# A change to a kernel

A Trainium2 kernel in raw Bass. Each change is traced through the code before it is run; then its result is given, and at the end why.

## The inputs

From the reference program:

~~~python
kernel_name = 'mk_conv_attn_hybrid_d2_conv_nchw256_r4_ddac19'
~~~

The reference program's inputs, by name, type and shape:

~~~text
x: float32 [4, 64, 56, 56]
L0_conv_w1c: float32 [32, 64]
L0_conv_b1c: float32 [32]
L0_conv_w2c: float32 [32, 64]
L0_conv_b2c: float32 [32]
L0_conv_w3c: float32 [64, 64]
L0_conv_b3c: float32 [64]
L0_conv_bn1_g: float32 [32]
L0_conv_bn1_b: float32 [32]
L0_conv_bn1_m: float32 [32]
L0_conv_bn1_v: float32 [32]
L0_conv_cw1: float32 [32, 32]
L0_conv_bn2_g: float32 [32]
L0_conv_bn2_b: float32 [32]
L0_conv_bn2_m: float32 [32]
L0_conv_bn2_v: float32 [32]
L0_conv_cw2: float32 [8, 32]
L0_conv_cw2_b: float32 [8]
L1_attn_att_w: float32 [192]
L1_attn_z_w: float32 [64, 128]
L1_attn_z_b: float32 [64]
L1_attn_r_w: float32 [64, 128]
L1_attn_r_b: float32 [64]
L1_attn_f_w: float32 [64, 128]
L1_attn_f_b: float32 [64]
L1_ffn_Wg: float32 [64, 8]
L1_ffn_bg: float32 [8]
L1_ffn_W1: float32 [8, 64, 256]
L1_ffn_b1: float32 [8, 256]
L1_ffn_W2: float32 [8, 256, 64]
L1_ffn_b2: float32 [8, 64]
~~~

## The kernel

This version passes the check below. Parts that the changes do not touch are left out, as marked.

~~~python
from contextlib import ExitStack
import numpy as np
import concourse.bass as bass
from concourse import mybir
F32 = mybir.dt.float32
F16 = mybir.dt.float16
ALU = mybir.AluOpType
ACT = mybir.ActivationFunctionType
AX = mybir.AxisListType
B, C, H, W = 4, 64, 56, 56
PIX = H * W
PAIRS = B // 2
# ... lines 13 to 18 left out
CH = ROWS * W
NCH = H // ROWS
# ... lines 21 to 30 left out
    at, out = 0, {}
# ... lines 32 to 42 left out
def conv_prepare(nc, x, consts, tok_c, cst, tok, x1, x2p, x3st, x3_dram, x3_sent):
    with ExitStack() as ctx:
        def sb(name, shape, dt=F32):
            return ctx.enter_context(nc.sbuf_tensor(name, shape, dt))
        def sem(name):
            return ctx.enter_context(nc.semaphore(name))
# ... lines 49 to 54 left out
        var = sb("cp_var", [128, PAIRS])
# ... lines 56 to 60 left out
        psx = ctx.enter_context(nc.psum_tensor("cp_psx", [128, 2, 4, BANK], F32))
# ... lines 62 to 80 left out
        def mat(name, i=0, n=128):
            a = CONV_COLS[name][0] + i * n
            return cst[:, a:a + n]
# ... lines 84 to 106 left out
                def link(ins):
                    n[0] += 1
                    ins.then_inc(dve, 1)
                    v.wait_ge(dve, n[0])
# ... lines 111 to 200 left out
def conv_main(nc, x, cst, front, win, x3_dram, x3_sent, conv_out, tres_in, last_in, early_added):
    with ExitStack() as ctx:
# ... lines 203 to 206 left out
        def sem(name):
            return ctx.enter_context(nc.semaphore(name))
        QCH = CH // NQ
        EXT = QCH // 2
        ND, RING = 3, 18
        diff = sb("cm_diff", [128, ND, NQ, CH])
        hid = sb("cm_hid", [128, 2, B, CH])
        lg = sb("cm_lg", [128, RING, CH])
# ... lines 215 to 254 left out
        def mat(name, n=128):
            a = CONV_COLS[name][0]
            return cst[:, a:a + n]
# ... lines 258 to 521 left out
TT = 128
NT = -(-PIX // TT)
LAST = PIX - (NT - 1) * TT
GROUP = 4
NG = -(-NT // GROUP)
E, HID = 8, 256
HT = E * HID // 128
EP = E // 2
# ... lines 530 to 536 left out
TVEC = {n: i for i, n in enumerate(["keep", "one", "wa", "wb", "wc", "bz", "br", "bf"])}
# ... lines 538 to 541 left out
def columns_of(k):
    return slice(k * CH, (k + 1) * CH) if isinstance(k, int) else bass.ds(k * CH, CH)
def tile_tokens(n):
    return TT if n < NT - 1 else LAST
def group_tiles(g):
    return range(GROUP * g, min(NT, GROUP * (g + 1)))
def attention(nc, tok, tres, xa, xhat, xT, xs, vh, vl, wa, attn, early_added, last_in, t1_dram, in_t, rden_dram):
    with ExitStack() as ctx:
# ... lines 550 to 553 left out
        def sem(name):
            return ctx.enter_context(nc.semaphore(name))
# ... lines 556 to 561 left out
        DP, DN = 16, CH // 16
# ... lines 563 to 571 left out
        halves = sb("at_halves", [DP, 2, DN])
        den = sb("at_den", [DP, DN])
        var = sb("at_var", [128, PAIRS, 2 * NT])
# ... lines 575 to 577 left out
        sq = flat[:, 0:NT * 128].rearrange("p (n c) -> p n c", c=128)
        hi = [attn[:, B - PAIRS + t, :].bitcast(F16)[:, 0:PIX] for t in range(PAIRS)]
        lo = [attn[:, B - PAIRS + t, :].bitcast(F16)[:, PIX:2 * PIX] for t in range(PAIRS)]
# ... lines 581 to 593 left out
        var_done = sem("at_var_done")
# ... lines 595 to 598 left out
        back_out = sem("at_back_out")
        hi_done = sem("at_hi_done")
        ready = sem("at_ready")
        chain = sem("at_chain")
        split = sem("at_split")
# ... lines 604 to 617 left out
        exp_done = sem("at_exp_done")
        sum_done = sem("at_sum_done")
# ... lines 620 to 626 left out
        def mat(name, i=0, n=128):
            a = TOK_COLS[name][0] + i * n
            return tok[:, a:a + n]
# ... lines 630 to 650 left out
        def back_bank(t, g):
            if t == 0:
                return ps_a if g % 2 else ps_m[:, RB - 1, :]
            return ps_s[:, 1, g % 2, :]
        def sum_rows(m):
            return slice(64, 128) if m % 2 == 0 else slice(0, 64)
        def group_rows(g):
            return tile_tokens(group_tiles(g)[-1])
# ... lines 659 to 663 left out
        with nc.Block() as block:
# ... lines 665 to 670 left out
                def stack(t):
                    sp.wait_ge(stored[t], 16)
                    sp.wait_ge(split, NG + t)
                    for i in range(2):
                        part = slice(64 * i, 64 * i + 64)
                        sp.dma_start(xs[0:64, 2 * t + i, :], hi[t][part, :]).then_inc(spread[2 * t + i], 16)
                        sp.dma_start(xs[64:128, 2 * t + i, :], lo[t][part, :]).then_inc(spread[2 * t + i], 16)
# ... lines 678 to 858 left out
            def _(act):
# ... lines 860 to 909 left out
                def first_half(t):
                    act.wait_ge(back_out, (t + 1) * NG)
                    act.activation(hi[t], xhat[:, t, :], ACT.Identity, bias=vec("one"),
                                   scale=vec("keep")).then_inc(hi_done, 1)
# ... lines 914 to 923 left out
            def _(v):
                n = [0]
                def link(ins):
                    n[0] += 1
                    ins.then_inc(chain, 1)
                    v.wait_ge(chain, n[0])
# ... lines 930 to 936 left out
                def by_row(tile, g):
                    tiles = group_tiles(g)
                    return tile[0:group_rows(g), tiles[0]:tiles[-1] + 1, :].rearrange("p n (i c) -> p (n i) c", i=2)
                def add(t):
# ... lines 941 to 954 left out
                def lower(g):
                    at = group_columns(g)
                    v.wait_ge(hi_done, g + 1)
                    v.scalar_tensor_tensor(out=lo[0][:, at], in0=back_bank(0, g)[:, 0:at.stop - at.start],
                                           scalar=vec("keep"), in1=hi[0][:, at], op0=ALU.mult,
                                           op1=ALU.subtract).then_inc(split, 1)
                def second_half(t):
                    v.wait_ge(hi_done, NG + t)
                    v.scalar_tensor_tensor(out=lo[t], in0=xhat[:, t, :], scalar=vec("keep"), in1=hi[t],
                                           op0=ALU.mult, op1=ALU.subtract).then_inc(split, 1)
# ... lines 965 to 974 left out
                for i in range(2):
                    part = slice(64 * i, 64 * i + 64)
# ... lines 977 to 980 left out
                for i in range(2):
                    part = slice(64 * i, 64 * i + 64)
                    v.tensor_copy(proj[part, i, 63:64], vec("wa")[part])
# ... lines 984 to 1002 left out
                def invert(n):
# ... lines 1004 to 1006 left out
                    v.reciprocal(den[:, :], den[:, :]).then_inc(inverted, 1)
                def body(b, q, i, par):
                    step = (b, q) if isinstance(q, int) else None
                    for e in range(RO):
                        if b < B:
                            v.wait_ge(rough_done, i * RO + e + 1)
                            v.tensor_reduce(mpart[:, e // NCH, e % NCH:e % NCH + 1], ps_m[0:NORM, e % RB, 0:CH],
                                            AX.X, ALU.max).then_inc(rough_max, 1)
# ... lines 1015 to 1027 left out
                    if b < B:
                        v.wait_ge(rough_max, i * RO + RO)
                        v.tensor_reduce(mtop[:, :], mpart[:, :, :], AX.X, ALU.max).then_inc(top_done, 1)
# ... lines 1031 to 1040 left out
def gates_and_experts(nc, tok, ffn_c, wa, xhat, xT, attn, tres, in_t, t1_dram, out):
    with ExitStack() as ctx:
        def sb(name, shape, dt=F32):
            return ctx.enter_context(nc.sbuf_tensor(name, shape, dt))
        def sem(name):
            return ctx.enter_context(nc.semaphore(name))
        R = NT * 2
        NHB = 8
# ... lines 1049 to 1056 stand in the diff
        wt = sb("wt", [128, PAIRS, PIX], F16)
        hb = sb("ge_hb", [128, 2])
        var = sb("ge_var", [128, R])
        rstd = sb("ge_rstd", [128, R])
        mhalf = sb("ge_mhalf", [128, R])
        lg = sb("ge_lg", [128, R, E])
        eq = sb("ge_eq", [128, R, E])
        one1 = sb("ge_one1", [128, R, E])
        best = sb("ge_best", [128, 4, R])
        hid = sb("ge_hid", [128, NHB, CH])
        wide = sb("ge_wide", [128, CH])
        part = sb("ge_part", [128, EP, CH])
# ... lines 1069 to 1083 stand in the diff
            return hidden_banks(b, k)[j % len(hidden_banks(b, k))]
        def back_bank(t, g):
            return ps[:, 4] if t == 0 else ps_n[:, 0]
# ... lines 1087 to 1091 left out
        tanh_done = sem("ge_tanh_done")
        used = sem("ge_used")
        dve = sem("ge_dve")
        wt_zero = sem("ge_wt_zero")
# ... lines 1096 to 1099 left out
        var_done = sem("ge_var_done")
        rstd_done = sem("ge_rstd_done")
        normed = sem("ge_normed")
        back = sem("ge_back")
        back_out = sem("ge_back_out")
        hi_done = sem("ge_hi_done")
        split = sem("ge_split")
# ... lines 1107 to 1113 stand in the diff
        w_out = sem("ge_w_out")
        h_done = sem("ge_h_done")
# ... lines 1116 to 1119 left out
        part_done = sem("ge_part_done")
        sum_done = sem("ge_sum_done")
        total_done = sem("ge_total_done")
        res_done = sem("ge_res_done")
        sent = sem("ge_sent")
        def mat(name, i=0, n=128):
            cols, tile = (FFN_COLS, ffn) if name in FFN_COLS else (TOK_COLS, tok)
            a = cols[name][0] + i * n
            return tile[:, a:a + n]
        def vec(name):
            a = TOK_COLS["tvec"][0] + TVEC[name]
            return tok[:, a:a + 1]
        def group_rows(g):
            return tile_tokens(group_tiles(g)[-1])
        def rows_of(g):
            return slice(2 * GROUP * g, min(R, 2 * GROUP * (g + 1)))
        def tokens_of(g):
            tiles = group_tiles(g)
            return tiles[0] * TT, sum(tile_tokens(n) for n in tiles)
# ... lines 1139 to 1147 stand in the diff
                        k = pair * 2 + i
                        body(b, k, b * NCH + k, (b, pair * 2 + i - 1))
        with nc.Block() as block:
            @block.sync
# ... lines 1152 to 1164 stand in the diff
                                 tres[64 * i:64 * i + 64, b // 2, columns_of(k)]).then_inc(sent, 16)
                units(sp, body)
                sp.wait_ge(sent, 16 * UNITS)
            @block.tensor
# ... lines 1169 to 1179 stand in the diff
                def gate_sums(n):
                    (t, k), j = divmod(n // 3, NCH), n % 3
                    pe.wait_ge(input_done, n + 1)
# ... lines 1183 to 1189 stand in the diff
                def turn(t, g):
                    at, n = tokens_of(g)
                    pe.wait_ge(used, t * NCH + min(NCH, -(-(at + n) // CH)))
# ... lines 1193 to 1199 stand in the diff
                                        tres[:, t, n * TT:n * TT + w], mat("centre"), start=True, stop=True)
# ... lines 1201 to 1207 stand in the diff
                        ins = pe.transpose(back_bank(t, g)[:, (n % GROUP) * TT:(n % GROUP) * TT + w],
                                           xT[0:w, t, n, :], mat("ident")[0:w, 0:w])
                    ins.then_inc(back, 1)
                def logits(t, g):
                    pe.wait_ge(back_out, t * NG + g + 1)
# ... lines 1213 to 1219 left out
                def turn_weights(t, g):
                    pe.wait_ge(w_done, t + 1)
                    if g >= 2:
                        pe.wait_ge(w_out, t * NG + g - 1)
                    for n in group_tiles(g):
                        w = tile_tokens(n)
                        ins = pe.transpose(ps_n[0:16, g % 2, n % GROUP * TT:n % GROUP * TT + w],
# ... lines 1227 to 1258 stand in the diff
                    ep = j // HP2
                    n, a, h = order(ep)[j % HP2]
                    if j % HP2 == 0 and (before or ep >= 2):
                        pe.wait_ge(part_done, u * EP + ep - 1)
                    pe.wait_ge(gelu_done, u * HT + j + 1)
                    ins = pe.matmul(ps_o[64 * a:64 * a + 64, ep % 2, 0:CH], mat("w2", n, C), hid[:, j % NHB, :],
                                    start=(h == 0), stop=(h == 1), tile_position=(0, 64 * a))
# ... lines 1266 to 1271 stand in the diff
                    pe.matmul(ps_w[:, 0:CH], spread16[:, s * 128:(s + 1) * 128], wt[:, b // 2, columns_of(k)],
                              start=True, stop=True).then_inc(wide_done, 1)
                def body(b, k, u, before):
# ... lines 1275 to 1281 stand in the diff
                        for h, w in enumerate((w1h, w1l)):
# ... lines 1283 to 1292 stand in the diff
                        for j in group:
# ... lines 1294 to 1303 left out
                        if HP2 + 2 in group and before:
# ... lines 1305 to 1311 stand in the diff
                    pe.matmul(ps_t[64 * i:64 * i + 64, 0:CH], mat("fold", 0, C), total[:, 1, :], start=True,
# ... lines 1313 to 1319 stand in the diff
                    outer(j, UNITS - 1, True)
                fold(B - 1, UNITS - 1)
            @block.scalar
            def _(act):
# ... lines 1324 to 1332 stand in the diff
                    tiles = group_tiles(g)
                    w = group_rows(g)
                    here = slice(tiles[0], tiles[-1] + 1)
                    bank = ps_n[0:w, g % 2, 0:128 * len(tiles)]
                    act.wait_ge(turned, t * NG + g + 1)
                    act.copy(xT[0:w, t, here, :].rearrange("p n c -> p (n c)"), bank)
                    act.activation(sq[t][0:w, here, :].rearrange("p n c -> p (n c)"), bank,
                                   ACT.Square).then_inc(turned_out, 1)
                def turn_back_out(t, g):
# ... lines 1342 to 1387 stand in the diff
                    for j in range(HT):
                        n = order(j // HP2)[j % HP2][0]
                        act.wait_ge(h_done, u * HT + j + 1)
                        if before or j >= NHB:
                            act.wait_ge(o_done, u * EP + j // HP2 - 1)
# ... lines 1393 to 1400 stand in the diff
                n_dve = [0]
                def link(ins):
                    n_dve[0] += 1
                    ins.then_inc(dve, 1)
                    v.wait_ge(dve, n_dve[0])
# ... lines 1406 to 1412 stand in the diff
                    link(v.scalar_tensor_tensor(out=f, in0=f, scalar=1.0, in1=z, op0=ALU.add, op1=ALU.mult))
                    link(v.tensor_tensor(r, r, f, ALU.add))
                    v.scalar_tensor_tensor(out=tres[:, t, at], in0=r, scalar=0.5, in1=tres[:, t, at],
                                           op0=ALU.mult, op1=ALU.add).then_inc(used, 1)
                def by_row(tile, g):
                    tiles = group_tiles(g)
                    return tile[0:group_rows(g), tiles[0]:tiles[-1] + 1, :].rearrange("p n (i c) -> p (n i) c", i=2)
                def variance(t, g):
                    w = group_rows(g)
                    v.wait_ge(turned_out, t * NG + g + 1)
                    link(v.tensor_reduce(var[0:w, rows_of(g)], by_row(sq[t], g), AX.X, ALU.add))
                    v.tensor_scalar(var[0:w, rows_of(g)], var[0:w, rows_of(g)], 1.0 / C, EPS, ALU.mult,
                                    ALU.add).then_inc(var_done, 1)
                def normalize(t, g):
                    at = by_row(xT[:, t, :, :], g)
# ... lines 1428 to 1436 stand in the diff
                        p = TT if a == 0 else LAST
                        bg = mat("bg", 0, 2 * E)[0:p].unsqueeze(1).broadcast_to([p, w - a, 2 * E])
                        ins = v.tensor_tensor(lg[0:p, 2 * a:2 * w, :].rearrange("p (n i) e -> p n (i e)", i=2),
                                              logit_bank(t)[0:p, 16 * a:16 * w].rearrange("p (n c) -> p n c", c=16),
                                              bg, ALU.add)
# ... lines 1442 to 1466 stand in the diff
                def weights_out(t, g):
                    at, n = tokens_of(g)
                    v.wait_ge(w_half, t * NG + g + 1)
                    v.tensor_tensor(wt[32:48, t, at:at + n], ps_n[0:16, g % 2, 0:n], wt[0:16, t, at:at + n],
                                    ALU.subtract).then_inc(w_out, 1)
# ... lines 1472 to 1517 stand in the diff
                        if before or ep >= 1:
                            v.wait_ge(part_done, u * EP + ep)
                        v.tensor_copy(wide[:, :], ps_w[:, 0:CH]).then_inc(wide_out, 1)
                        v.wait_ge(o_done, u * EP + ep + 1)
                        v.wait_ge(wide_out, u * EP + ep + 1)
                        if ep == 1 and before:
                            residual(*before, u - 1)
                        if before:
                            v.wait_ge(sum_done, u * 3)
# ... lines 1527 to 1534 stand in the diff
                    v.wait_ge(total_done, u + 1)
                    v.tensor_tensor(at, at, ps_t[64 * i:64 * i + 64, 0:CH], ALU.add).then_inc(res_done, 1)
# ... lines 1537 to 1539 left out
            def _(pool):
                def root(t, g):
                    w = group_rows(g)
# ... lines 1543 to 1578 stand in the diff
    tok = np.zeros((128, TOK_N), f)
# ... lines 1580 to 1582 left out
        at = cols[name][0] + i * a.shape[1]
# ... lines 1584 to 1621 left out
    v[:, TVEC["wa"]] = np.tile(a[:C], 2)
# ... lines 1623 to 1628 left out
def build(nc, x, conv_c, tok_c, ffn_c, out):
# ... lines 1630 to 1633 left out
    with ExitStack() as whole:
# ... lines 1635 to 1641 left out
        wa = sb("wa", [128, 3 * C])
# ... lines 1643 to 1655 left out
        xhat = second_window(win)
        with nc.sbuf_tensor("attn", [128, B, PIX], F32) as attn:
# ... lines 1658 to 1666 left out
        at = CONV_COLS[name][0] + i * a.shape[1]
# ... lines 1668 to 1723 left out
~~~

## The check

Each version is built for the chip and then run in the instruction-level simulator with its race detector on. The run must end, and the outputs must be finite and agree with the reference within bounds. A version can fail by a data race, a semaphore race, a deadlock, NaN or inf, wrong values, a read of memory that it has not written, or a refusal by the build. The simulator fills memory that was never written with NaN and refuses most reads of bytes that still belong to an earlier tile.

## Change 1, to the kernel above

~~~diff
--- before.py
+++ after.py
@@ -1049,8 +1049,11 @@
         NB = PAIRS * NCH
         UNITS = B * NCH
         HP2 = HT // EP
-        WIDE_AT = 5
-        TURN_D, BACK_D = 2, 5
+        HALF = 4 * GROUP * TT
+        EARLY, SECOND_AT, WIDE_AT = 2, 6, 12
+        PLAIN = NCH + EARLY
+        TURN_D, BACK_D = 3, 6
+        FRONT = NG + BACK_D + 1
         ffn = sb("ffn", [128, FFN_N])
         w1h = sb("w1h", [128, E * HID], F16)
         w1l = sb("w1l", [128, E * HID], F16)
@@ -1069,15 +1072,27 @@
         total = sb("ge_total", [128, 2, CH])
         spread16 = sb("ge_spread16", [128, 2 * EP * 128], F16)
         ps = ctx.enter_context(nc.psum_tensor("ge_ps", [128, 8, BANK], F32))
-        g3 = hid[:, 0:6, :].rearrange("p (g j) n -> p g j n", j=3)
         own = [attn[:, 2 * t:2 * t + 2, :].rearrange("p b n -> p (b n)") for t in range(PAIRS)]
+        spent = own[0][:, PIX:PIX + 6 * CH].rearrange("p (j n) -> p j n", n=CH)
         sq = [own[t][:, 0:NT * 128].rearrange("p (n c) -> p n c", c=128) for t in range(PAIRS)]
         own16 = [own[t].bitcast(F16).rearrange("p (b n) -> p b n", b=4) for t in range(PAIRS)]
         hi = [own16[t][:, 2, :] for t in range(PAIRS)]
         lo = [own16[t][:, 3, :] for t in range(PAIRS)]
         ps_o, ps_w, ps_t, ps_n = ps[:, 2:4], ps[:, 4], ps[:, 5], ps[:, 6:8]
         def narrow(b, k):
-            return b == 0 and k < WIDE_AT
+            return b < 2 and b * NCH + k < WIDE_AT
+        def gate_tile(t, k, j):
+            if t == 0:
+                return hid[:, 3 * (k % 2) + j, :]
+            if k == 0:
+                return part[:, j, :]
+            if k == 1:
+                return total[:, j - 1, :] if j else part[:, EP - 1, :]
+            return spent[:, 3 * (k % 2) + j, :]
+        def gate_bank(n):
+            return ps[:, n % 4] if n < 3 * PLAIN else ps_n[:, n % 2]
+        def cut(p):
+            return slice(0, HALF) if p == 0 else slice(HALF, PIX)
         def hidden_banks(b, k):
             return (0, 1) if narrow(b, k) else (0, 1, 6, 7)
         def hidden_bank(b, k, j):
@@ -1107,7 +1122,7 @@
         stacked = [sem(f"ge_stacked{t}") for t in range(PAIRS)]
         logits_done = sem("ge_logits_done")
         diff_done = sem("ge_diff_done")
-        exp_done = sem("ge_exp_done")
+        share_done = sem("ge_share_done")
         w_done = sem("ge_w_done")
         w_turned = sem("ge_w_turned")
         w_half = sem("ge_w_half")
@@ -1139,9 +1154,9 @@
         def order(ep):
             return [((2 * ep + a) * 2 + h, a, h) for h in range(2) for a in range(2)]
         def units(eng, body):
-            for k in range(NCH):
-                body(0, k, k, (0, k - 1) if k else None)
-            for b in range(1, B):
+            for u in range(2 * NCH):
+                body(*divmod(u, NCH), u, divmod(u - 1, NCH) if u else None)
+            for b in range(2, B):
                 body(b, 0, b * NCH, (b - 1, NCH - 1))
                 with eng.Fori(0, NCH // 2) as pair:
                     for i in (1, 2):
@@ -1152,13 +1167,19 @@
             def _(sp):
                 sp.dma_start(ffn[:, :], ffn_c).then_inc(ffn_in, 16)
                 sp.dma_start(tres[:, 1, :], t1_dram[1]).then_inc(in_t[1], 16)
-                for t in range(PAIRS):
-                    sp.wait_ge(split, t + 1)
+                def stack(t, p):
+                    sp.wait_ge(split, t * NG + (4 if p == 0 else NG))
+                    at = cut(p)
                     for i in range(2):
                         part_i = slice(64 * i, 64 * i + 64)
-                        sp.dma_start(own16[t][0:64, i, :], hi[t][part_i, :]).then_inc(stacked[t], 16)
-                        sp.dma_start(own16[t][64:128, i, :], lo[t][part_i, :]).then_inc(stacked[t], 16)
+                        sp.dma_start(own16[t][0:64, i, at], hi[t][part_i, at]).then_inc(stacked[t], 16)
+                        sp.dma_start(own16[t][64:128, i, at], lo[t][part_i, at]).then_inc(stacked[t], 16)
+                for p in range(2):
+                    stack(0, p)
                 def body(b, k, u, before):
+                    if (b, k) == (1, NCH - 1):
+                        for p in range(2):
+                            stack(1, p)
                     sp.wait_ge(res_done, u + 1)
                     i = b % 2
                     sp.dma_start(bass.AP(tensor=out.tensor, offset=b * C * PIX + k * CH, ap=[[PIX, C], [1, CH]]),
@@ -1169,11 +1190,15 @@
             def _(pe):
                 def gate_input(n):
                     (t, k), j = divmod(n // 3, NCH), n % 3
-                    if n >= 4:
+                    if n >= 3 * PLAIN + 2:
+                        pe.wait_ge(tanh_done, n - 1)
+                    elif n == 3 * PLAIN:
+                        pe.wait_ge(w_out, NG)
+                    elif n >= 4 and n < 3 * PLAIN:
                         pe.wait_ge(tanh_done, n - 3)
                     for i in range(2):
                         part = slice(64 * i, 64 * i + 64)
-                        ins = pe.matmul(ps[part, n % 4, 0:CH], mat("wx", 2 * j + i, C)[part, :],
+                        ins = pe.matmul(gate_bank(n)[part, 0:CH], mat("wx", 2 * j + i, C)[part, :],
                                         xhat[part, t, columns_of(k)], start=True, stop=False,
                                         tile_position=(64 * i, 64 * i))
                     ins.then_inc(input_done, 1)
@@ -1183,7 +1208,7 @@
                     for i in range(2):
                         part = slice(64 * i, 64 * i + 64)
                         other = slice(64 - 64 * i, 128 - 64 * i)
-                        ins = pe.matmul(ps[part, n % 4, 0:CH], wa[other, j * C:(j + 1) * C],
+                        ins = pe.matmul(gate_bank(n)[part, 0:CH], wa[other, j * C:(j + 1) * C],
                                         attn[other, 2 * t + 1, columns_of(k)], start=False, stop=True,
                                         tile_position=(64 - 64 * i, 64 * i))
                     ins.then_inc(gate_done, 1)
@@ -1193,7 +1218,7 @@
                     if g >= 2:
                         pe.wait_ge(turned_out, t * NG + g - 1)
                     elif t > 0:
-                        pe.wait_ge(w_out, t * NG)
+                        pe.wait_ge(tanh_done, 3 * NB)
                     for n in group_tiles(g):
                         w = tile_tokens(n)
                         ins = pe.matmul(ps_n[0:w, g % 2, (n % GROUP) * 128:(n % GROUP) * 128 + 128],
@@ -1201,7 +1226,9 @@
                     ins.then_inc(turned, 1)
                 def turn_back(t, g):
                     pe.wait_ge(normed, t * NG + g + 1)
-                    if g >= 1:
+                    if g >= 1 and t == 0:
+                        pe.wait_ge(split, g)
+                    elif g >= 1:
                         pe.wait_ge(back_out, t * NG + g)
                     for n in group_tiles(g):
                         w = tile_tokens(n)
@@ -1227,32 +1254,42 @@
                                            lg[0:w, 2 * n:2 * n + 2, :].rearrange("p r e -> p (r e)"),
                                            mat("ident")[0:w, 0:w])
                     ins.then_inc(w_turned, 1)
-                for i in range(NB):
-                    for n in range(3 * i, 3 * i + 3):
-                        gate_input(n)
-                        if n >= 1:
-                            gate_sums(n - 1)
-                    if i == NB - 1:
-                        gate_sums(3 * NB - 1)
+                for i in range(FRONT):
+                    if i < PLAIN:
+                        for n in range(3 * i, 3 * i + 3):
+                            gate_input(n)
+                            if n >= 1:
+                                gate_sums(n - 1)
+                    if i == PLAIN - 1:
+                        gate_sums(3 * PLAIN - 1)
                     if 0 <= i - TURN_D < NG:
                         turn(0, i - TURN_D)
                     if 0 <= i - BACK_D < NG:
                         turn_back(0, i - BACK_D)
                     if i == BACK_D + 1:
                         pe.wait_ge(ffn_in, 16)
-                    if 0 <= i - BACK_D - 1 < NG:
+                    if i > BACK_D:
                         logits(0, i - BACK_D - 1)
-                for g in range(NG):
-                    turn_weights(0, g)
-                def aside(k, j):
-                    if k == 0 and j % 2 == 0 and j // 2 < NG:
+                def aside(u, j):
+                    for at, groups in (((0, 0), (0, 1)), ((0, 2), (2, 3)), ((0, 6), (4, 5)), ((0, 10), (6,))):
+                        if (u, j) == at:
+                            for g in groups:
+                                turn_weights(0, g)
+                    if 1 <= u <= NCH - EARLY and j in (0, 4, 8, 12):
+                        n = 3 * (PLAIN + u - 1) + j // 4
+                        if j < 12:
+                            gate_input(n)
+                        if j > 0:
+                            gate_sums(n - 1)
+                    if u == SECOND_AT and j % 2 == 0 and j // 2 < NG:
                         turn(1, j // 2)
-                    if k == 2 and j % 2 == 0 and j // 2 < NG:
+                    if u == SECOND_AT + 2 and j % 2 == 0 and j // 2 < NG:
                         turn_back(1, j // 2)
-                    if k == 2 and j % 2 == 1 and j >= 3:
+                    if u == SECOND_AT + 2 and j % 2 == 1 and j >= 3:
                         logits(1, (j - 3) // 2)
-                    for at, groups in (((3, 14), (0, 1)), ((4, 2), (2, 3)), ((4, 6), (4, 5)), ((4, 10), (6,))):
-                        if (k, j) == at:
+                    for at, groups in (((SECOND_AT + 4, 6), (0, 1)), ((SECOND_AT + 4, 10), (2, 3)),
+                                       ((SECOND_AT + 4, 14), (4, 5)), ((SECOND_AT + 5, 2), (6,))):
+                        if (u, j) == at:
                             for g in groups:
                                 turn_weights(1, g)
                 def outer(j, u, before):
@@ -1266,6 +1303,8 @@
                     if j % HP2 == HP2 - 1:
                         ins.then_inc(o_done, 1)
                 def weights(b, k, u, ep):
+                    if b == 0 and ep == 0:
+                        pe.wait_ge(w_out, min(NG, (columns_of(k).stop - 1) // (GROUP * TT) + 1))
                     if ep >= 1 or not (isinstance(u, int) and u == 0):
                         pe.wait_ge(wide_out, u * EP + ep)
                     s = (b % 2) * EP + ep
@@ -1275,7 +1314,7 @@
                     def hidden(j):
                         n = order(j // HP2)[j % HP2][0]
                         behind = len(hidden_banks(b, k))
-                        if b == 0 and k == WIDE_AT and j < 4:
+                        if isinstance(u, int) and u == WIDE_AT and j < 4:
                             behind = 2
                         if before or j >= behind:
                             pe.wait_ge(gelu_done, u * HT + j - behind + 1)
@@ -1283,10 +1322,12 @@
                             ins = pe.matmul(ps[:, hidden_bank(b, k, j), 0:CH], w[:, n * 128:(n + 1) * 128],
                                             own16[b // 2][:, b % 2, columns_of(k)], start=(h == 0), stop=(h == 1))
                         ins.then_inc(h_done, 1)
-                    if b % 2 == 0 and isinstance(k, int) and k == 0:
-                        pe.wait_ge(stacked[b // 2], 64)
-                    if b == 0 and k in (0, WIDE_AT):
-                        pe.wait_ge(w_out, NG if k == 0 else 2 * NG)
+                    if b == 0 and k in (0, 4):
+                        pe.wait_ge(stacked[0], 64 if k == 0 else 128)
+                    if b == 2 and isinstance(k, int):
+                        pe.wait_ge(stacked[1], 128)
+                    if isinstance(u, int) and u == WIDE_AT:
+                        pe.wait_ge(w_out, 2 * NG)
                     size = 2 if narrow(b, k) else HP2
                     for first in range(0, HT, size):
                         group = range(first, first + size)
@@ -1305,7 +1346,7 @@
                             fold(before[0], u - 1)
                         if narrow(b, k):
                             for j in group:
-                                aside(k, j)
+                                aside(u, j)
                 def fold(b, u):
                     i = b % 2
                     pe.wait_ge(sum_done, u * 3 + 3)
@@ -1313,7 +1354,7 @@
                               stop=True, tile_position=(0, 64 * i)).then_inc(total_done, 1)
                 pe.wait_ge(cast, 2)
                 pe.wait_ge(w1l_done, 1)
-                pe.wait_ge(tanh_done, 3 * NB)
+                pe.wait_ge(tanh_done, 3 * PLAIN)
                 units(pe, body)
                 weights(B - 1, NCH - 1, UNITS - 1, EP - 1)
                 for j in range(HT - HP2, HT):
@@ -1324,9 +1365,11 @@
                 def tanh(t, k, j):
                     g = t * NCH + k
                     act.wait_ge(gate_done, 3 * g + j + 1)
-                    if j == 0 and g >= 2:
+                    if j == 0 and (2 <= g < NCH or k >= EARLY + 2):
                         act.wait_ge(used, g - 1)
-                    act.activation(g3[:, g % 2, j, :], ps[:, (3 * g + j) % 4, 0:CH], ACT.Tanh,
+                    elif j == 0 and t == 1 and k == EARLY:
+                        act.wait_ge(stacked[0], 128)
+                    act.activation(gate_tile(t, k, j), gate_bank(3 * g + j)[:, 0:CH], ACT.Tanh,
                                    bias=vec("bz") if j == 0 else hb[:, j - 1:j],
                                    scale=1.0 if j == 0 else 0.5).then_inc(tanh_done, 1)
                 def turn_out(t, g):
@@ -1342,46 +1385,47 @@
                     at, n = tokens_of(g)
                     act.wait_ge(back, t * NG + g + 1)
                     act.copy(xhat[:, t, at:at + n], back_bank(t, g)[:, 0:n]).then_inc(back_out, 1)
-                def first_half(t):
-                    act.wait_ge(back_out, (t + 1) * NG)
-                    act.copy(hi[t], xhat[:, t, :]).then_inc(hi_done, 1)
-                def weight_exp(t):
+                    if t == 0:
+                        act.copy(hi[t][:, at:at + n], back_bank(t, g)[:, 0:n]).then_inc(hi_done, 1)
+                def share(t):
                     act.wait_ge(diff_done, t + 1)
-                    act.activation(best[:, 2, :], best[:, 1, :], ACT.Exp).then_inc(exp_done, 1)
+                    act.activation(best[:, 2, :], best[:, 1, :], ACT.Tanh, scale=0.5).then_inc(share_done, 1)
                 def weights_half(t, g):
                     at, n = tokens_of(g)
                     act.wait_ge(w_turned, t * NG + g + 1)
                     act.copy(wt[0:16, t, at:at + n], ps_n[0:16, g % 2, 0:n]).then_inc(w_half, 1)
                 act.wait_ge(dve, 1)
-                for i in range(NB):
-                    for j in range(3):
-                        tanh(*divmod(i, NCH), j)
+                for i in range(FRONT):
+                    if i < PLAIN:
+                        for j in range(3):
+                            tanh(*divmod(i, NCH), j)
                     if 0 <= i - TURN_D < NG:
                         turn_out(0, i - TURN_D)
                     if 0 <= i - BACK_D < NG:
                         turn_back_out(0, i - BACK_D)
-                    if i == 3:
+                    if i == 4:
                         act.wait_ge(ffn_in, 16)
                         act.copy(w1h[:, :], mat("w1", 0, E * HID)).then_inc(cast, 1)
-                    if i == 4:
+                    if i == 5:
                         act.copy(spread16[:, :], mat("spread", 0, 2 * EP * 128)).then_inc(cast, 1)
-                    if i == BACK_D + NG:
-                        first_half(0)
-                weight_exp(0)
+                share(0)
                 act.wait_ge(wt_zero, 2)
-                for g in range(NG):
-                    weights_half(0, g)
-                def aside(k, j):
-                    if k == 0 and j % 2 == 1 and j // 2 < NG:
+                def aside(u, j):
+                    for at, groups in (((0, 1), (0, 1)), ((0, 3), (2, 3)), ((0, 7), (4, 5)), ((0, 11), (6,))):
+                        if (u, j) == at:
+                            for g in groups:
+                                weights_half(0, g)
+                    if 1 <= u <= NCH - EARLY and j in (5, 9, 13):
+                        tanh(1, EARLY + u - 1, (j - 5) // 4)
+                    if u == SECOND_AT and j % 2 == 1 and j // 2 < NG:
                         turn_out(1, j // 2)
-                    if k == 2 and j % 2 == 1 and j // 2 < NG:
+                    if u == SECOND_AT + 2 and j % 2 == 1 and j // 2 < NG:
                         turn_back_out(1, j // 2)
-                    if (k, j) == (3, 1):
-                        first_half(1)
-                    if (k, j) == (3, 11):
-                        weight_exp(1)
-                    for at, groups in (((3, 15), (0, 1)), ((4, 3), (2, 3)), ((4, 7), (4, 5)), ((4, 11), (6,))):
-                        if (k, j) == at:
+                    if (u, j) == (SECOND_AT + 4, 5):
+                        share(1)
+                    for at, groups in (((SECOND_AT + 4, 7), (0, 1)), ((SECOND_AT + 4, 11), (2, 3)),
+                                       ((SECOND_AT + 4, 15), (4, 5)), ((SECOND_AT + 5, 3), (6,))):
+                        if (u, j) == at:
                             for g in groups:
                                 weights_half(1, g)
                 def body(b, k, u, before):
@@ -1393,8 +1437,8 @@
                         act.activation(hid[:, j % NHB, :], ps[:, hidden_bank(b, k, j), 0:CH], ACT.Gelu,
                                        bias=mat("b1", n, 1)).then_inc(gelu_done, 1)
                         if narrow(b, k):
-                            aside(k, j)
-                act.wait_ge(used, NB)
+                            aside(u, j)
+                act.wait_ge(used, NCH)
                 units(act, body)
             @block.vector
             def _(v):
@@ -1406,7 +1450,7 @@
                 def residual_of_gates(t, k):
                     g = t * NCH + k
                     at = columns_of(k)
-                    z, r, f = (g3[:, g % 2, j, :] for j in range(3))
+                    z, r, f = (gate_tile(t, k, j) for j in range(3))
                     v.wait_ge(in_t[t], 16)
                     v.wait_ge(tanh_done, 3 * (g + 1))
                     v.scalar_tensor_tensor(out=r, in0=r, scalar=1.0, in1=xhat[:, t, at], op0=ALU.add, op1=ALU.mult)
@@ -1428,9 +1472,11 @@
                     v.wait_ge(rstd_done, t * NG + g + 1)
                     v.tensor_tensor(at, at, rstd[0:group_rows(g), rows_of(g)].unsqueeze(2).broadcast_to(list(at.shape)),
                                     ALU.mult).then_inc(normed, 1)
-                def second_half(t):
-                    v.wait_ge(hi_done, t + 1)
-                    v.tensor_tensor(lo[t], xhat[:, t, :], hi[t], ALU.subtract).then_inc(split, 1)
+                def lower(g):
+                    at, n = tokens_of(g)
+                    v.wait_ge(hi_done, g + 1)
+                    v.tensor_tensor(lo[0][:, at:at + n], back_bank(0, g)[:, 0:n], hi[0][:, at:at + n],
+                                    ALU.subtract).then_inc(split, 1)
                 def biased(t):
                     v.wait_ge(logits_done, (t + 1) * NG)
                     for a, w in ((0, NT - 1), (NT - 1, NT)):
@@ -1442,25 +1488,24 @@
                     link(ins)
                 def wide_best(i):
                     return best[:, i, :].unsqueeze(2).broadcast_to([128, R, E])
-                def largest(i, out):
+                def largest(i):
+                    link(v.tensor_reduce(best[:, i, :], lg[:, :, :], AX.X, ALU.max))
+                def ranked(i):
                     rank = mat("rank", 0, E).unsqueeze(1).broadcast_to([128, R, E])
-                    link(v.tensor_reduce(best[:, i, :], lg[:, :, :], AX.X, ALU.max))
                     link(v.tensor_tensor(eq[:, :, :], lg[:, :, :], wide_best(i), ALU.is_equal))
                     link(v.tensor_tensor(eq[:, :, :], eq[:, :, :], rank, ALU.mult))
                     link(v.tensor_reduce(best[:, 3, :], eq[:, :, :], AX.X, ALU.max))
-                    link(v.tensor_tensor(out, eq[:, :, :], wide_best(3), ALU.is_equal))
                 def first_expert():
-                    largest(0, one1[:, :, :])
+                    link(v.tensor_tensor(one1[:, :, :], eq[:, :, :], wide_best(3), ALU.is_equal))
                     link(v.scalar_tensor_tensor(out=lg[:, :, :], in0=one1[:, :, :], scalar=-3.0e38, in1=lg[:, :, :],
                                                 op0=ALU.mult, op1=ALU.add))
                 def second_expert():
-                    largest(1, eq[:, :, :])
+                    link(v.tensor_tensor(eq[:, :, :], eq[:, :, :], wide_best(3), ALU.is_equal))
                     v.tensor_tensor(best[:, 1, :], best[:, 1, :], best[:, 0, :], ALU.subtract).then_inc(diff_done, 1)
                 def weights(t):
-                    v.wait_ge(exp_done, t + 1)
-                    link(v.tensor_scalar(best[:, 3, :], best[:, 2, :], 1.0, None, ALU.add))
-                    link(v.reciprocal(best[:, 0, :], best[:, 3, :]))
-                    link(v.tensor_tensor(best[:, 1, :], best[:, 2, :], best[:, 0, :], ALU.mult))
+                    v.wait_ge(share_done, t + 1)
+                    v.tensor_scalar(best[:, 0, :], best[:, 2, :], -0.5, 0.5, ALU.mult, ALU.add)
+                    link(v.tensor_scalar(best[:, 1, :], best[:, 2, :], 0.5, 0.5, ALU.mult, ALU.add))
                     v.tensor_tensor(one1[:, :, :], one1[:, :, :], wide_best(0), ALU.mult)
                     link(v.tensor_tensor(eq[:, :, :], eq[:, :, :], wide_best(1), ALU.mult))
                     v.tensor_tensor(lg[:, :, :], one1[:, :, :], eq[:, :, :], ALU.add).then_inc(w_done, 1)
@@ -1472,46 +1517,65 @@
                 a = TOK_COLS["tvec"][0] + TVEC["br"]
                 link(v.tensor_scalar(hb[:, :], tok[:, a:a + 2], 0.5, None, ALU.mult))
                 v.memset(lg[:, :, :], 0.0)
-                for i in range(NB):
-                    residual_of_gates(*divmod(i, NCH))
+                for i in range(FRONT):
+                    if i < NCH:
+                        residual_of_gates(0, i)
                     if 0 <= i - TURN_D < NG:
                         variance(0, i - TURN_D)
                     if 0 <= i - TURN_D - 1 < NG:
                         normalize(0, i - TURN_D - 1)
-                    if i == 5:
+                    if i == BACK_D + 1:
                         v.wait_ge(cast, 1)
                         v.tensor_tensor(w1l[:, :], mat("w1", 0, E * HID), w1h[:, :], ALU.subtract).then_inc(w1l_done, 1)
-                    if i == BACK_D + NG:
-                        biased(0)
-                        first_expert()
+                    if i > BACK_D:
+                        lower(i - BACK_D - 1)
+                biased(0)
+                largest(0)
+                ranked(0)
+                first_expert()
+                largest(1)
+                ranked(1)
                 second_expert()
                 weights(0)
                 v.wait_ge(wt_zero, 2)
-                for g in range(NG):
-                    weights_out(0, g)
-                def aside(k, ep):
-                    for at, groups in (((0, 1), (0, 1)), ((0, 2), (2, 3)), ((0, 3), (4, 5)), ((1, 0), (6,))):
-                        if (k, ep) == at:
+                residual_of_gates(1, 0)
+                weights_out(0, 0)
+                weights_out(0, 1)
+                residual_of_gates(1, 1)
+                def aside(u, ep):
+                    for at, groups in (((0, 0), (2, 3)), ((0, 1), (4, 5)), ((0, 2), (6,))):
+                        if (u, ep) == at:
+                            for g in groups:
+                                weights_out(0, g)
+                    if 2 <= u <= NCH - EARLY + 1 and ep == 0:
+                        residual_of_gates(1, EARLY + u - 2)
+                    n = SECOND_AT
+                    for at, groups in (((n, 1), (0, 1)), ((n, 2), (2, 3)), ((n, 3), (4, 5)), ((n + 1, 0), (6,))):
+                        if (u, ep) == at:
                             for g in groups:
                                 variance(1, g)
-                    for at, groups in (((1, 0), (0, 1)), ((1, 1), (2, 3)), ((1, 2), (4, 5)), ((1, 3), (6,))):
-                        if (k, ep) == at:
+                    for at, groups in (((n + 1, 0), (0, 1)), ((n + 1, 1), (2, 3)), ((n + 1, 2), (4, 5)), ((n + 1, 3), (6,))):
+                        if (u, ep) == at:
                             for g in groups:
                                 normalize(1, g)
-                    if (k, ep) == (2, 3):
+                    if (u, ep) == (n + 2, 3):
                         biased(1)
-                    if (k, ep) == (3, 0):
+                        largest(0)
+                    if (u, ep) == (n + 3, 0):
+                        ranked(0)
+                    if (u, ep) == (n + 3, 1):
                         first_expert()
-                    if (k, ep) == (3, 1):
+                        largest(1)
+                    if (u, ep) == (n + 3, 2):
+                        ranked(1)
+                    if (u, ep) == (n + 3, 3):
                         second_expert()
-                    if (k, ep) == (3, 2):
+                    if (u, ep) == (n + 4, 0):
                         weights(1)
-                    for at, groups in (((3, 3), (0, 1)), ((4, 0), (2, 3)), ((4, 1), (4, 5)), ((4, 2), (6,))):
-                        if (k, ep) == at:
+                    for at, groups in (((n + 4, 1), (0, 1)), ((n + 4, 2), (2, 3)), ((n + 4, 3), (4, 5)), ((n + 5, 0), (6,))):
+                        if (u, ep) == at:
                             for g in groups:
                                 weights_out(1, g)
-                    if (k, ep) == (5, 0):
-                        second_half(1)
                 def body(b, k, u, before):
                     for ep in range(EP):
                         v.wait_ge(wide_done, u * EP + ep + 1)
@@ -1527,8 +1591,8 @@
                         v.scalar_tensor_tensor(out=part[:, ep, :], in0=ps_o[:, ep % 2, 0:CH], scalar=mat("b2", ep, 1),
                                                in1=wide[:, :], op0=ALU.add,
                                                op1=ALU.mult).then_inc(part_done, 1)
-                        if b == 0:
-                            aside(k, ep)
+                        if narrow(b, k):
+                            aside(u, ep)
                 def residual(b, k, u):
                     i = b % 2
                     at = tres[64 * i:64 * i + 64, b // 2, columns_of(k)]
@@ -1543,36 +1607,39 @@
                     pool.wait_ge(var_done, t * NG + g + 1)
                     pool.tensor_tensor(rstd[0:w, rows_of(g)], var[0:w, rows_of(g)], mhalf[0:w, rows_of(g)],
                                        ALU.pow).then_inc(rstd_done, 1)
+                def halves(g):
+                    at, n = tokens_of(g)
+                    pool.wait_ge(back_out, NG + g + 1)
+                    pool.tensor_copy(hi[1][:, at:at + n], xhat[:, 1, at:at + n]).then_inc(hi_done, 1)
+                    pool.wait_ge(hi_done, NG + g + 1)
+                    pool.tensor_tensor(lo[1][:, at:at + n], xhat[:, 1, at:at + n], hi[1][:, at:at + n],
+                                       ALU.subtract).then_inc(split, 1)
+                def aside(u, n):
+                    if u == SECOND_AT:
+                        root(1, 2 * n)
+                        root(1, 2 * n + 1)
+                    if (u, n) == (SECOND_AT + 1, 0):
+                        root(1, NG - 1)
+                    if SECOND_AT + 3 <= u and 3 * (u - SECOND_AT - 3) + n < NG:
+                        halves(3 * (u - SECOND_AT - 3) + n)
+                pool.wait_ge(dve, 1)
                 pool.memset(mhalf[:, :], -0.5).then_inc(wt_zero, 1)
-                pool.wait_ge(wt_zero, 1)
+                pool.memset(wt[:, :, :].rearrange("p t n -> p (t n)").bitcast(F32), 0.0).then_inc(wt_zero, 1)
+                pool.wait_ge(wt_zero, 2)
                 for g in range(NG):
                     root(0, g)
-                pool.memset(wt[:, :, :], 0.0).then_inc(wt_zero, 1)
-                pool.wait_ge(wt_zero, 2)
-                pool.wait_ge(hi_done, 1)
-                pool.tensor_tensor(lo[0], xhat[:, 0, :], hi[0], ALU.subtract).then_inc(split, 1)
                 def body(b, k, u, before):
-                    if b == 0 and k == 1:
-                        root(1, NG - 1)
-                    pool.wait_ge(part_done, u * EP + 2)
-                    pool.tensor_tensor(total[:, 0, :], part[:, 0, :], part[:, 1, :], ALU.add).then_inc(sum_done, 1)
-                    if b == 0 and k == 0:
-                        root(1, 0)
-                        root(1, 1)
-                    pool.wait_ge(part_done, u * EP + 3)
-                    pool.wait_ge(sum_done, u * 3 + 1)
-                    pool.tensor_tensor(total[:, 0, :], total[:, 0, :], part[:, 2, :], ALU.add).then_inc(sum_done, 1)
-                    if b == 0 and k == 0:
-                        root(1, 2)
-                        root(1, 3)
-                    pool.wait_ge(part_done, u * EP + 4)
-                    pool.wait_ge(sum_done, u * 3 + 2)
-                    if before:
-                        pool.wait_ge(total_done, u)
-                    pool.tensor_tensor(total[:, 1, :], total[:, 0, :], part[:, 3, :], ALU.add).then_inc(sum_done, 1)
-                    if b == 0 and k == 0:
-                        root(1, 4)
-                        root(1, 5)
+                    for n in range(3):
+                        pool.wait_ge(part_done, u * EP + n + 2)
+                        if n == 2 and before:
+                            pool.wait_ge(total_done, u)
+                        if n > 0:
+                            pool.wait_ge(sum_done, u * 3 + n)
+                        out = total[:, n // 2, :]
+                        pool.tensor_tensor(out, part[:, 0, :] if n == 0 else total[:, 0, :], part[:, n + 1, :],
+                                           ALU.add).then_inc(sum_done, 1)
+                        if narrow(b, k):
+                            aside(u, n)
                 units(pool, body)
 def token_constants(w):
     f = np.float32
~~~

### Trace

1. The hunks in order.
- Constants: `HALF`, `EARLY`=2, `SECOND_AT`=6, `WIDE_AT`=12, `PLAIN`, `TURN_D`=3, `BACK_D`=6, `FRONT`.
- Tiles: `g3` becomes `gate_tile` (`hid`, `part`, `total`, `spent`); `gate_bank` and `cut` are added; `narrow` spans two batches.
- Semaphores: `exp_done` becomes `share_done`.
- `units`: two batches unrolled.
- SP: `stack(t, p)` makes eight DMAs per `stacked[t]`, in two halves.
- PE: gates move into asides on `ps_n`; waits on `stacked`, `w_out`, `split` change.
- ACT: `hi[0]` is written per group in `turn_back_out`; `share` uses Tanh.
- DVE: `lower(g)`, the split of `largest`/`ranked`, a new aside schedule.
- Pool: `halves(g)`, one 32-bit memset of `wt`, looped sums.

2. Sizes. PIX=3136, NT=25, LAST=64, NG=7, HT=16, HP2=4. The `ROWS` line is left out; the use of `NCH // 2` pairs with i in (1, 2) needs an odd NCH, and 7 chunks with CH=448 fit a 512-word bank. Then NB=14, PLAIN=9, FRONT=14, HALF=2048.

3. Gates in asides. For u=1, n is 27 to 29 on banks 7, 6, 7; for u=5, n is 39 to 41, and j=12 issues `gate_sums(41)`. ACT runs `tanh(1, u+1, 0..2)` at j=5, 9, 13, so indices 27 to 41 match. n=27 waits `w_out` 7, which releases both `ps_n` banks; n=29 waits `tanh_done` 28, and the reader of bank 7 for n=27 is the 28th tanh. The banks close.

4. Could `turn(1, g)` hang at u=6? `used` stands at 13 once unit 5's `residual_of_gates(1, 5)` is done, and `turn(1, 4)` needs 7+ceil(2560/448)=13. `turn(1, 5)` at j=10 needs 14, made by DVE at (6, ep 0), which needs the first `o_done` of that unit. The lines placing `outer` are partly left out; the tail loop `range(HT - HP2, HT)` suggests a lag of HP2, which puts that outer before j=10. No cycle shows in the printed lines.

5. The second pair's routing. `share(1)` is at (10, j=5) and `weights(1)` at (10, ep 0): DVE has already posted `wide_out` for ep 0, and ACT's first six gelus need no later part. Relative to the old version, the PE `turn_weights` slots and DVE `weights_out` slots shift together by eight j and two ep. Pool `root(1, 6)` at (7, 0) follows DVE `variance(1, 6)` at (7, 0), and `normalize(1, 6)` comes at (7, 3). These waits can all be met.

6. `spent` is `own[0][:, PIX:PIX+2688]`, the floats that hold `hi[0]` and part of `lo[0]`. Its first writer is `tanh(1, 2, 0)`, behind `act.wait_ge(stacked[0], 128)`. All eight DMAs give exactly 128, so both halves have been read by then. The alias closes.

7. Does the first use of the stacked data have the same cover? SP runs `for p in range(2): stack(0, p)`. The first call waits `split` 4, then issues four DMAs with `.then_inc(stacked[t], 16)`. The second waits `split` 7 and issues four more on the same semaphore. Nothing between them waits for `stacked[0]` to reach 64.

PE at u=0 does `pe.wait_ge(stacked[0], 64 if k == 0 else 128)`. All eight DMAs may be in flight, so 64 can be reached by a mix, such as six engine counts of the later DMAs standing in for an unfinished first-half one.

8. Does issue from one SP queue close this? The Trainium skill's DMA page says completion is not FIFO per issuing engine, and that two DMAs in flight on one semaphore can let a wait pass before the earlier has fully landed.

Does some other order hold the second set until after PE's wait? SP's second call needs only `split` 7, from DVE `lower(6)`, which needs `hi_done` 7 from ACT. None of that follows PE's wait on `stacked[0]`. Before the change the value 64 was the total of four DMAs; now it is an intermediate value that different increments can meet. The wait is ambiguous on every schedule. For `stacked[1]` the only wait is 128, the total, so that pair closes.

9. Early `hi[0]` against `sq[0]`. `sq[0]` is floats 0 to 3200 of `own[0]`, while `hi[0]` starts at float 3136. `turn_out(0, 6)` writes rows 0:64, floats 3072 to 3200, at i=9. `turn_back_out(0, 0)` now writes `hi[0][:, 0:512]` at i=6, three trips before. So the Square overwrites `hi[0][0:64, 0:128]` with fp32 bits. The old `first_half(0)` ran at i=12, after the Square.

10. Is that overwrite a race? `lower(0)` reads those columns earlier; PE waits `split` 2 in `turn_back(0, 2)` at i=8, before `turn(0, 6)` at i=9, so the read is ordered ahead of the Square. The stacking DMA needs `split` 4, behind `hi_done` 4, which ACT posts at i=9 after `turn_out(0, 6)`. Everything is ordered, so the DMA surely picks up the wrong bytes. The low halves of fp32 squares, read as fp16, will include exponents of all ones, so NaN or inf would stand among those bytes.

11. Remaining places. `lower` reads bank 4 on DVE after ACT's copy through `hi_done`, and PE's next `turn_back` waits `split`. `halves` uses SBUF only, legal for Pool, and waits its own `hi_done`. The `wt` memset covers 2*3136 fp16, a whole number of words. `weights` at b=0 waits `w_out` 1 for k=0 (columns to 448 of 512) and 7 for k=6. These close.

12. Ranking. Two certain faults exist: the shared `stacked[0]` count and the overwritten `hi[0]`. The race detector acts during the run. The forecast is a semaphore race, with NaN or inf from `hi[0]` as the next candidate.

Verdict before the run: it fails with a semaphore race (chance of passing: 3 in 100).

### Result

The version deadlocked.

~~~text
DeadlockException: Deadlock detected!
simulate(): machine quiescent with 41 timeline(s) still parked — deadlock:
  core 0 I-14658: parked on SemWait { wait: SyncWait { sync_type: semaphore, id: 210, ant_name: Some("ge_split"), wait_mode: sem_ge_imm, wait_value: Some(4), wait_reg: None }, receive_overhead_ns: 0 }
  core 0 I-14974: parked on SemWait { wait: SyncWait { sync_type: semaphore, id: 210, ant_name: Some("ge_split"), wait_mode: sem_ge_imm, wait_value: Some(1), wait_reg: None }, receive_overhead_ns: 29 }
  core 0 I-17641: parked on SemWait { wait: SyncWait { sync_type: semaphore, id: 194, ant_name: Some("ge_gate_done"), wait_mode: sem_ge_imm, wait_value: Some(24), wait_reg: None }, receive_overhead_ns: 8 }
[cut]
~~~

## Trying a fix

The message, cut after three waits, has SP awaiting `split` 4, PE awaiting `split` 1 and ACT awaiting `gate_done` 24. PE is in `turn_back(0, 1)`, trip 7. `split` 1 comes from `lower(0)`, but the change puts it last in DVE's trip 7, behind `variance(0, 4)`. That needs `turned_out` 5 from ACT's `turn_out(0, 4)`, queued behind `tanh(1, 0, 2)`, which awaits 24. `gate_sums(23)` posts it in PE's trip 8, behind `turn_back(0, 1)`: a cycle. `lower` must precede `variance` in its trip; its `hi_done` 1 comes from ACT's trip 6. Hidden behind it stand the faults of steps 7 and 9: SP must await 64 before its second set, and tile 24's squares must leave `hi[0]`; slot 0 is spent by then.

~~~diff
--- before.py
+++ after.py
@@ -1092,4 +1092,7 @@
         def gate_bank(n):
             return ps[:, n % 4] if n < 3 * PLAIN else ps_n[:, n % 2]
+        def squares(t, g):
+            at = 0 if (t, g) == (0, NG - 1) else GROUP * g
+            return sq[t][0:group_rows(g), at:at + len(group_tiles(g)), :]
         def cut(p):
             return slice(0, HALF) if p == 0 else slice(HALF, PIX)
@@ -1175,6 +1178,7 @@
                         sp.dma_start(own16[t][0:64, i, at], hi[t][part_i, at]).then_inc(stacked[t], 16)
                         sp.dma_start(own16[t][64:128, i, at], lo[t][part_i, at]).then_inc(stacked[t], 16)
-                for p in range(2):
-                    stack(0, p)
+                stack(0, 0)
+                sp.wait_ge(stacked[0], 64)
+                stack(0, 1)
                 def body(b, k, u, before):
                     if (b, k) == (1, NCH - 1):
@@ -1380,5 +1384,5 @@
                     act.wait_ge(turned, t * NG + g + 1)
                     act.copy(xT[0:w, t, here, :].rearrange("p n c -> p (n c)"), bank)
-                    act.activation(sq[t][0:w, here, :].rearrange("p n c -> p (n c)"), bank,
+                    act.activation(squares(t, g).rearrange("p n c -> p (n c)"), bank,
                                    ACT.Square).then_inc(turned_out, 1)
                 def turn_back_out(t, g):
@@ -1465,5 +1469,6 @@
                     w = group_rows(g)
                     v.wait_ge(turned_out, t * NG + g + 1)
-                    link(v.tensor_reduce(var[0:w, rows_of(g)], by_row(sq[t], g), AX.X, ALU.add))
+                    link(v.tensor_reduce(var[0:w, rows_of(g)], squares(t, g).rearrange("p n (i c) -> p (n i) c", i=2),
+                                         AX.X, ALU.add))
                     v.tensor_scalar(var[0:w, rows_of(g)], var[0:w, rows_of(g)], 1.0 / C, EPS, ALU.mult,
                                     ALU.add).then_inc(var_done, 1)
@@ -1519,4 +1524,6 @@
                 v.memset(lg[:, :, :], 0.0)
                 for i in range(FRONT):
+                    if i > BACK_D:
+                        lower(i - BACK_D - 1)
                     if i < NCH:
                         residual_of_gates(0, i)
@@ -1528,6 +1535,4 @@
                         v.wait_ge(cast, 1)
                         v.tensor_tensor(w1l[:, :], mat("w1", 0, E * HID), w1h[:, :], ALU.subtract).then_inc(w1l_done, 1)
-                    if i > BACK_D:
-                        lower(i - BACK_D - 1)
                 biased(0)
                 largest(0)
~~~

In trip i, `lower(i - 7)` needs only ACT's trip i - 1, so PE's `split` waits can be met. `lower(3)` still follows `variance(0, 6)`, so stacking cannot overwrite unread squares. Slot 0 was read by `variance(0, 0)`, ordered before `turn(0, 6)` through `normed` 1. SP's added wait orders the later counts after the 64 that PE awaits. The remaining risk is a further fault in the aside schedule or the left-out lines that place `weights` and `outer`. Chance of passing: 77 in 100.

The patched version passed the check.

The run confirms that the front loop's cycle is gone and that the six edits pass together; the patched version was not run on a chip. It cures the deadlock. The cures for steps 7 and 9 were not tested alone. "`lower` must precede `variance`" is too strong: issuing `gate_sums(23)` in trip 7 would also cut the cycle. "SP must await 64" is too: a second semaphore would keep the two stacking sets' overlap, given up here.

## Why change 1 failed

The rule is in the code: an engine blocked on a wait cannot reach the later instruction that would satisfy it. Until the last gate trip, a trip's third sum runs in PE's next trip, because `gate_sums(n - 1)` runs after `gate_input(n)`. The old wait, `back_out` g, came from ACT's previous trip, whose last sum PE issues at the head of the current trip, so the lag was harmless. A chip would hang too.

The trace in hindsight. Steps 9 and 10 followed some front-loop trips for the overwrite, but no step ran that loop across engines for a hang. Step 4 tested the asides for a hang, and step 11 closed the new wait with "PE's next `turn_back` waits `split`", assuming that `split` arrives. Step 10's `split` 2 does give its order, but only in a run that gets that far. Writing trip 7 of PE, ACT and DVE side by side would have shown that `gate_sums(23)` follows the wait on `split` 1.

Step 12 therefore ranked faults that execution never reached: SP was parked at `split` 4, before its first stacking DMA. The ambiguous `stacked[0]` count of steps 7 and 8 is real: the second set's increments were ordered neither after PE's wait for 64 nor after the increments which that wait counts. The overlap of `sq[0]` with `hi[0]` in step 9 is real by the addresses, but step 10's NaN was only possible. The patched version mends both; since the failing run stopped earlier and the next run had both mended, no run shows either.

To carry over. When a change adds a wait, or moves a wait or the instruction that meets it, write out in issue order the engines that the wait depends on. Then check that neither that instruction nor anything ahead of it needs, directly or through another engine, work queued behind the wait. In a loop, include work that lags into the next trip.
